# A change to a kernel

A Trainium2 kernel in raw Bass. Each change is traced through the code before it is run; then its result is given, and at the end why.

## The inputs

From the reference program:

~~~python
kernel_name = 'mk_gnn_ffn_d1_gnn_r8_6fe119'
~~~

The reference program's inputs, by name, type and shape:

~~~text
x: float32 [6250, 256]
src: int32 [200000]
dst: int32 [200000]
edge_attr_2: float32 [200000, 2]
L0_gnn_W_forward: float32 [64, 256]
L0_gnn_W_reverse: float32 [64, 256]
L0_gnn_attn_forward: float32 [1, 4, 64]
L0_ffn_gate_w: float32 [256, 16]
L0_ffn_gate_b: float32 [16]
L0_ffn_w1: float32 [16, 256, 512]
L0_ffn_b1: float32 [16, 512]
L0_ffn_w2: float32 [16, 512, 256]
L0_ffn_b2: float32 [16, 256]
L0_ffn_gamma: float32 [256]
L0_ffn_beta: float32 [256]
~~~

## The kernel

This version passes the check below. Parts that the changes do not touch are left out, as marked.

~~~python
from contextlib import ExitStack
import concourse.bass as bass
from concourse import mybir
F32 = mybir.dt.float32
BF16 = mybir.dt.bfloat16
F32R = mybir.dt.float32r
I32 = mybir.dt.int32
U32 = mybir.dt.uint32
ALU = mybir.AluOpType
ACT = mybir.ActivationFunctionType
AX = mybir.AxisListType
ds = bass.ds
P = 128
N = 6250
D = 256
HD = 64
HEADS = 4
NT = -(-N // P)
NP = NT * P
LAST = N - (NT - 1) * P
U = 7
NG = NT // U
TRIPLE = 3
PARTS = [0, 3] + list(range(6, NT, 6)) + [NT]
NPART = len(PARTS) - 1
assert all(p % TRIPLE == 0 for p in PARTS[:-1])
MOST = max(b - a for a, b in zip(PARTS, PARTS[1:]))
assert NG * U == NT and NG % 2 == 1
EDGES = 200000
K = 16
CHUNK = K * P
RING = 2
EARLY = 1
EARLY_SETS = 8
NCH = -(-EDGES // (CHUNK * RING)) * RING
NIT = NCH // RING
W = 16
WSH = 4
UPC = 8
KU = K // UPC
NU = NCH * UPC
UB = NU // 7
FILL = 2
HOT = 2 * FILL
# ... lines 45 to 55 stand in the diff
COLS = HD + HEADS
ROW = 2 * COLS
NCB = NCH // 2
assert NCB <= P and UB <= P and UB * 7 == NU
# ... lines 60 to 65 left out
assert LEAST >= 6 and NT == 2 * (LEAST - 4) + NT % (LEAST - 4)
NJ = (2 * N + E * (P - 1)) // P + 1
# ... lines 68 to 70 left out
assert LISTED < NG and (2 * LISTED * U * P - E * (P - 1)) // P >= FIRST
# ... lines 72 to 79 left out
def after(eng, sem, count):
    if isinstance(count, int) and count <= 0:
        return
    eng.wait_ge(sem, count)
def settle(eng, turns):
    eng.sem_inc(turns, 1)
# ... lines 86 to 105 left out
def build(nc, x, edge, src_hot, src_hot_t, dst, attr, w_fwd, w_rev, w_fwd_t, w_rev_t, attn_t, gate_w, gate_b,
          w1, b1, w2, b2, gamma, beta, out):
    table = nc.dram_tensor("node_table", (NP, ROW), F32).ap()
    keys = nc.dram_tensor("hot_keys", (HOT + NF, P), F32).ap()
    dispatched = nc.dram_tensor("dispatched", (SLOTS, XROW), F32).ap()
    expert_rows = nc.dram_tensor("expert_rows", (2 * NP, D), F32).ap()
    with ExitStack() as whole:
        def tensors(ctx):
            def sb(name, shape, dt=F32):
                return ctx.enter_context(nc.sbuf_tensor(name, shape, dt))
            def ps(name, shape, dt=F32):
                return ctx.enter_context(nc.psum_tensor(name, shape, dt))
            def sem(name):
                return ctx.enter_context(nc.semaphore(name))
            return sb, ps, sem
        sb, _, sem = tensors(whole)
# ... lines 122 to 143 left out
        hot_rows = sem("one_hot_rows_summed")
# ... lines 145 to 148 left out
        with ExitStack() as graph:
# ... lines 150 to 164 left out
            with ExitStack() as nodes:
                node_sb, _, _ = tensors(nodes)
                token_rows = node_sb("token_rows", [P, NT, D])
# ... lines 168 to 170 left out
def stage_edges(nc, tensors, g):
# ... lines 172 to 175 left out
    with ExitStack() as edges:
        esb, _, esem = tensors(edges)
        parts = esb("parts", [P, NT, 2, ROW], F32R)
        assert 2 * ROW >= D
        x_at = NP + W
        assert x_at + NT * D <= HEADS * (NP + W)
        x_rows = g["shared"][:, x_at:x_at + NT * D].rearrange("p (t d) -> p t d", t=NT)
        dst_rel = esb("dst_rel", [P, NCH * K])
        firsts = esb("firsts", [1, NU], I32)
# ... lines 185 to 193 stand in the diff
        s_x, hot_rows, keys = (g[n] for n in ("s_x", "hot_rows", "keys"))
        sources = 2 * NCH * K
        assert 9 * P + 2 * D + sources <= NP + W
        attr_head = g["shared"][:, 9 * P + 2 * D:9 * P + 2 * D + sources].rearrange("p (d c) -> p d c", d=2)
        zeroed = esem("first_sums_zeroed")
        x_zeroed = esem("other_sums_zeroed")
        index = esb("index", [P, RING, 3, K], I32)
        rows = esb("rows", [P, RING, K, ROW])
        chunk_at = 4 * MOST * ROW - EARLY * K * ROW
        assert EARLY_SETS * ROW <= chunk_at and chunk_at + 5 * NCH <= ((RING - EARLY) * K - FILL) * ROW
        index_ready = [esem(f"index_ready{s}") for s in range(RING)]
        gathered = [esem(f"gathered{s}") for s in range(RING)]
        prepared = esem("edges_prepared")
        def gather(pool, s, ks, done):
            for k in ks:
                pool.indirect_dma_start(out=rows[:, s, k, :], out_offset=None, in_=table,
                                        in_offset=bass.IndirectOffsetOnAxis(ap=index[:, s, 0, k:k + 1], axis=0))\
                    .then_inc(done, 16)
        with ExitStack() as ctx:
            sb, ps, sem = tensors(ctx)
            dst_i = dst_rel[:, :].bitcast(I32)
            attn_sb = sb("attn_sb", [HD, HEADS])
            w_all = sb("w_all", [P, KC, ROW])
# ... lines 217 to 224 left out
            spare = g["shared"]
            hot_key = spare[:, 0:3 * P].rearrange("p (b e) -> p b e", b=3)
            hot_late = spare[:, 3 * P:9 * P].rearrange("p (m b e) -> p m b e", m=2, b=3)
# ... lines 228 to 232 left out
            row = [lohi[0:1, 0, :], lohi[0:1, 1, :], behind[0:1, :]]
# ... lines 234 to 245 left out
            s_ident = sem("ident_ready")
# ... lines 247 to 267 left out
            s_init = sem("pool_steps")
            s_hot = sem("one_hot_sources_moved")
            part_of = [max(i for i in range(NPART) if PARTS[i] <= t) for t in range(NT)]
            pairs = -(-NT // 2)
            triples = -(-NT // TRIPLE)
            def pair(q):
                return range(2 * q, min(2 * q + 2, NT))
            def triple(j):
                return range(TRIPLE * j, min(TRIPLE * j + TRIPLE, NT))
            def by_act(j):
                return j % 3 == 2
            def copied(n):
                return (s_tabc[0], n // 3), (s_tabc[1], n - n // 3)
# ... lines 281 to 288 stand in the diff
                a, b = PARTS[i], PARTS[i + 1]
                return dram[a * P:b * P, :].rearrange("(u p) d -> p u d", p=P)
            @block.sync
            def _(sp):
                def load(i):
                    sp.dma_start(x_rows[:, PARTS[i]:PARTS[i + 1], :], rows_of(x, i)).then_inc(s_x[i % 4], 16)
                for d, (nat, tr) in enumerate(((g["w_fwd"], g["w_fwd_t"]), (g["w_rev"], g["w_rev_t"]))):
                    sp.dma_start(w_nat[:, d, :], nat).then_inc(s_w, 16)
                    sp.dma_start(w_all[:, :, d * COLS:d * COLS + HD],
                                 tr.rearrange("(c p) f -> p c f", p=P)).then_inc(s_w, 16)
                sp.dma_start(attn_sb[:, :], g["attn_t"]).then_inc(s_w, 16)
                for i in range(NPART):
                    after(sp, s_x[i % 4], 16 * (i // 4))
                    load(i)
# ... lines 303 to 309 stand in the diff
                sp.dma_start(attr_head, attr).then_inc(s_edge, 16)
                for i in range(NPART):
                    for copies, n in copied_part(i):
# ... lines 313 to 319 stand in the diff
            def _(pool):
                pool.memset(ident[:, :], 0.0).then_inc(s_init, 1)
                pool.wait_ge(s_init, 1)
                pool.affine_select(out=ident[:, :], in_=ident[:, :], compare_op=ALU.not_equal, fill=1.0,
                                   base=0, pattern=[[-1, P]], channel_multiplier=1).then_inc(s_ident, 1)
# ... lines 325 to 330 stand in the diff
                pool.wait_ge(s_hot, 32)
                def clear_x(i):
                    for copies, n in copied_part(i):
# ... lines 334 to 355 stand in the diff
                                       part_of_parts(i, 0).bitcast(F32), ALU.subtract).then_inc(s_init, 1)
                    clear_x(i)
                for i in range(LATE, NPART):
                    clear_x(i)
                for v in range(4):
                    pool.wait_ge(s_stored[v], 16 * ((NPART + 3 - v) // 4))
                pool.wait_ge(s_max, 2 * NPART)
                pool.wait_ge(s_init, parts_done)
                pool.wait_ge(s_low, low_late)
                for s in range(RING):
                    pool.wait_ge(index_ready[s], 16)
                    gather(pool, s, range(KG, K), early_rows)
                for s in range(EARLY + 1):
                    gather(pool, s, range(KG if s < EARLY else EARLY_SETS), gathered[s])
            @block.scalar
            def _(act):
                def copy(q):
                    n = len(pair(q))
                    act.wait_ge(s_xt, q + 1)
                    if q >= 3:
                        act.wait_ge(s_tab, (2 * q - 5) // TRIPLE + 1)
                    act.activation(x_tr[:, q % 3, 0:n, :, :].rearrange("p w c n -> p (w c n)"),
                                   p_xt[:, q % 3, 0:n * D], ACT.Copy).then_inc(s_xtc, 1)
                def table_copy(j):
                    i = part_of[TRIPLE * j]
                    act.wait_ge(s_tab, j + 1)
                    act.wait_ge(s_rstd, i + 1)
                    if i >= 4:
                        act.wait_ge(s_stored[i % 4], 16 * (i // 4))
                        act.wait_ge(s_max, 2 * (i - 3))
                        act.wait_ge(s_init, low_at[i - 4])
                    for t in triple(j):
                        u = t - PARTS[i]
                        m = t % TRIPLE
                        last = act.activation(tab[:, i % 4, u, :], p_tab[:, j % 3, m * ROW:(m + 1) * ROW], ACT.Copy,
                                              scale=rstd[:, i % 4, u:u + 1])
# ... lines 392 to 400 left out
                def high(i):
                    for copies, n in copied_part(i):
                        act.wait_ge(copies, n)
                    act.activation(part_of_parts(i, 0), tab[:, i % 4, 0:PARTS[i + 1] - PARTS[i], :],
                                   ACT.Copy).then_inc(s_part, 1)
# ... lines 406 to 432 left out
                act.wait_ge(s_hot, 48)
# ... lines 434 to 436 left out
            def _(pe):
                pe.wait_ge(s_ident, 1)
# ... lines 439 to 469 left out
                pe.wait_ge(s_ident, 3)
# ... lines 471 to 511 left out
            def _(dve):
# ... lines 513 to 549 left out
                def table_copy(j):
# ... lines 551 to 554 left out
                    if i >= 4:
                        dve.wait_ge(s_stored[i % 4], 16 * (i // 4))
                        dve.wait_ge(s_max, 2 * (i - 3))
                        dve.wait_ge(s_init, low_at[i - 4])
# ... lines 559 to 577 left out
                for i in range(NPART):
                    mine = [j for j in range(PARTS[i] // TRIPLE, -(-PARTS[i + 1] // TRIPLE)) if not by_act(j)]
                    coming = PARTS[i + 3] - PARTS[i + 2] if i + 2 < NPART else 0
# ... lines 581 to 595 left out
                dve.wait_ge(s_max, 2 * NPART)
                dve.tensor_copy(ten[:, 0:8], tab_max[:, :, :].rearrange("p d h -> p (d h)")).then_inc(s_ten, 1)
                for i in range(LATE, NPART):
                    dve.wait_ge(s_part, i + 1)
                    dve.tensor_tensor(part_of_parts(i, 1), tab[:, i % 4, 0:PARTS[i + 1] - PARTS[i], :],
                                      part_of_parts(i, 0).bitcast(F32), ALU.subtract).then_inc(s_low, 1)
# ... lines 602 to 604 left out
                dve.tensor_reduce(lohi[:, 0, :], by_unit, AX.X, ALU.min).then_inc(s_lohi, 1)
                dve.tensor_reduce(lohi[:, 1, :], by_unit, AX.X, ALU.max).then_inc(s_lohi, 1)
# ... lines 607 to 611 left out
                for m, (of, op) in enumerate(((p_xt, ALU.min), (p_tab, ALU.max))):
                    dve.tensor_reduce(lohi_c[0:UB, m, :], of[0:UB, :, :].rearrange("p a (b q) -> p (a b) q", q=P)
                                      [:, 0:7, :], AX.X, op).then_inc(s_lohi, 1)
                dve.wait_ge(s_mp, 2)
                dve.tensor_reduce(ten_max[:, :], p_d[0:10, 0:P], AX.X, ALU.max).then_inc(s_tenc, 1)
                dve.wait_ge(s_mp, 3)
                for m, of in enumerate((p_xt, p_tab)):
                    dve.tensor_copy(row[m][:, 0:4 * UB], of[0:1, 0, 0:4 * UB])
                    dve.tensor_copy(row[m][:, 4 * UB:NU], of[0:1, 1, 0:3 * UB]).then_inc(s_lohi, 1)
                dve.wait_ge(s_lohi, 6)
                by_chunk = [row[m].rearrange("p (c u) -> p c u", u=UPC) for m in range(3)]
                base, most, widest, count, until = (chunk[:, m, :] for m in range(5))
# ... lines 624 to 628 left out
                dve.sem_inc(s_lohi, 1)
# ... lines 630 to 646 left out
                for h, (lo_b, behind_b) in enumerate(((p_a, p_c), (p_b, p_tab[:, 1, :]))):
                    half = slice(h * (NU // 2), (h + 1) * (NU // 2))
                    dve.tensor_tensor(by_unit[:, half, :], by_unit[:, half, :],
                                      lo_b[:, 0:NU // 2].unsqueeze(2).broadcast_to([P, NU // 2, KU]),
                                      ALU.subtract)
# ... lines 652 to 657 left out
                link(dve.tensor_reduce(small[:, 8:9], small[:, 4:8], AX.X, ALU.max))
# ... lines 659 to 661 left out
                dve.wait_ge(s_init, 2)
                dve.tensor_copy(neg_shift[:, :], p_d[:, 2 * P:2 * P + 1]).then_inc(prepared, 1)
        with ExitStack() as ctx:
            sb, ps, sem = tensors(ctx)
            msg = sb("msg", [P, K, MSG])
            hot = sb("hot", [P, K, W], BF16)
            hot_ex = sb("hot_ex", [P, K, HEADS, W])
            raw = sb("raw", [P, K, HEADS])
            score = sb("score", [P, K, HEADS])
            rel_x = sb("rel_x", [P, K])
# ... lines 672 to 687 stand in the diff
            fwd_part = sem("forward_part_ready")
            rev_score = sem("reverse_scores_ready")
            raw_ready = sem("raw_scores_ready")
            msg_ready = sem("messages_ready")
# ... lines 692 to 695 left out
            val_ready = sem("weighted_hot_ready")
            summed = sem("window_summed")
            added = sem("window_added")
            x_hot = sem("extra_hot_ready")
# ... lines 700 to 707 stand in the diff
                for s in range(begun, RING):
                    step(s, s, 0, loaded)
                with eng.Fori(1, NIT - 2) as it:
                    loaded = begin(it)
                    for s in range(RING):
                        step(it * RING + s, s, it, loaded)
                for it in range(NIT - 2, NIT):
                    loaded = begin(it)
                    for s in range(RING):
                        step(it * RING + s, s, it, loaded)
            def final(c):
                return isinstance(c, int) and c == NCH - 1
            def arrived(c, it):
                return 16 * (KG * it + (K_LAST if final(c) else K if whole(it) else KG))
            def whole(it):
                return isinstance(it, int) and it == NIT - 1
            def all_rows(eng, c, s, it):
                eng.wait_ge(gathered[s], arrived(c, it))
                if isinstance(it, int) and it == 0:
                    eng.wait_ge(early_rows, 16 * HOT)
                elif not whole(it):
                    eng.wait_ge(hot_kept, 2 * (fill_of(s, it) + FILL))
            def fill_of(s, it):
                return (it - 1) * HOT + s * FILL
            def coming(s, it, ahead, j):
                t, jt = (s + ahead) % RING, it + (s + ahead) // RING
                if isinstance(jt, int) and not 0 < jt < NIT - 1:
                    return None
                return fill_of(t, jt) + j, t, jt, j
# ... lines 737 to 743 left out
            def sum_units(pe, psum, weighted, units):
                per = K // units
                for k in range(K):
                    u = k // per
                    last = pe.matmul(psum[0:MSG, u * HEADS * W:(u + 1) * HEADS * W], msg[:, k, :],
                                     weighted[:, k, :, :].rearrange("p h w -> p (h w)"),
                                     start=(k % per == 0), stop=(k % per == per - 1))
                return last
            @block.sync
# ... lines 753 to 759 stand in the diff
                    sp.wait_ge(attr_ready, c - RING + 1)
                    sp.dma_start(index[:, s, :, :], edge[c] if isinstance(c, int)
                                 else edge[ds(c, 1)].rearrange("a p m k -> (a p) m k")).then_inc(index_ready[s], 16)
                sp.wait_ge(early_rows, 16 * HOT)
                chunks(sp, lambda it: None, step, RING)
            @block.gpsimd
            def _(pool):
                def step(c, s, it, _):
                    pool.wait_ge(index_ready[s], 16 * (it + 1))
                    after(pool, msg_ready, c - RING + 1)
                    settle(pool, turns)
                    begun = EARLY_SETS if isinstance(c, int) and c == EARLY else 0
                    sets = K_LAST if final(c) else K if whole(it) else KG
# ... lines 773 to 781 left out
                    pool.wait_ge(msg_ready, c)
# ... lines 783 to 785 left out
                chunks(pool, lambda it: None, step, EARLY)
            @block.scalar
            def _(act):
                def step(c, s, it, _):
# ... lines 790 to 810 stand in the diff
                def begin(it):
                    return load_own(pe, extras[:, ds(it * RING, RING)], EXTRA * (MAXWIN + 2))
                def step(c, s, it, loaded):
                    if coming(s, it, 1, 1):
                        fetch(*coming(s, it, 1, 1))
                    pe.wait_ge(msg_ready, c + 1)
                    pe.wait_ge(val_ready, c + 1)
                    after(pe, added, UPC * c)
                    sum_units(pe, p_win[:, :], hot_ex[:, :, :, :], UPC).then_inc(summed, 1)
                    extra_sums(c, loaded[s])
                    if coming(s, it, 2, 0):
                        fetch(*coming(s, it, 2, 0))
                def extra_sums(c, word):
                    with pe.If(word > EXTRA - 1):
                        ahead, = load(pe, before[:, ds(c, 1)], NCH * (MAXWIN + 1))
                        with pe.Fori(0, word >> 13) as j:
                            pe.wait_ge(x_hot, ahead + j + 1)
                            sum_units(pe, p_x, hot_ex[:, :, :, :], 1).then_inc(x_summed, 1)
# ... lines 829 to 844 stand in the diff
                chunks(pe, begin, step)
            @block.vector
            def _(dve):
                def begin(it):
                    return load_own(dve, extras[:, ds(it * RING, RING)], EXTRA * (MAXWIN + 2))
                def first_of(word):
                    return nc.s_assert_within(word & (EXTRA - 1), 0, NP - 1)
                def add_window(psum, node):
                    to = acc[:, :, ds(node, W)]
                    return dve.tensor_tensor(to, to, psum.rearrange("p (h w) -> p h w", h=HEADS), ALU.add)
                def step(c, s, it, loaded):
                    all_rows(dve, c, s, it)
                    dve.wait_ge(attr_ready, c + 1)
                    dve.tensor_tensor(rows[:, s, :, 0:COLS], rows[:, s, :, 0:COLS],
                                      attr_p[:, 0, :].unsqueeze(2).broadcast_to([P, K, COLS]), ALU.mult)\
                       .then_inc(fwd_part, 1)
                    dve.tensor_tensor(p_part[:, :, :], rows[:, s, :, COLS:COLS + HD],
                                      attr_p[:, 1, :].unsqueeze(2).broadcast_to([P, K, HD]), ALU.mult)\
                       .then_inc(rev_part, 1)
# ... lines 864 to 871 stand in the diff
                    dve.tensor_tensor(hot[:, :, :],
                                      dst_rel[:, ds(c * K, K)].unsqueeze(2).broadcast_to([P, K, W]),
                                      iota_p.unsqueeze(1).broadcast_to([P, K, W]), ALU.is_equal)\
                       .then_inc(hot_ready, 1)
                    dve.wait_ge(fwd_part, c + 1)
                    dve.wait_ge(rev_score, c + 1)
                    dve.tensor_tensor(raw[:, :, :], rows[:, s, :, HD:COLS], rev_p, ALU.add).then_inc(raw_ready, 1)
# ... lines 879 to 886 stand in the diff
                    dve.tensor_tensor(run_max[:, 0:real, :], run_max[:, 0:real, :], score[:, 0:real, :], ALU.max)\
                       .then_inc(max_taken, 1)
                    dve.wait_ge(rev_part, c + 1)
                    after(dve, summed, c)
                    dve.tensor_tensor(msg[:, :, 0:HD], rows[:, s, :, 0:HD], p_part[:, :, :], ALU.add)\
                       .then_inc(msg_ready, 1)
                    dve.wait_ge(hot_ready, c + 1)
                    dve.wait_ge(exp_ready, c + 1)
                    dve.tensor_tensor(
                        hot_ex[:, :, :, :],
                        hot[:, :, :].unsqueeze(2).broadcast_to([P, K, HEADS, W]),
# ... lines 898 to 931 stand in the diff
                    for u in range(UPC):
                        after(dve, added, c * UPC + u)
                        add_window(p_win[0:MSG, u * HEADS * W:(u + 1) * HEADS * W], words[u])\
                            .then_inc(added, 1)
                def extra_windows(c, s, word):
                    with dve.If(word > EXTRA - 1):
                        ahead, = load(dve, before[:, ds(c, 1)], NCH * (MAXWIN + 1))
                        dve.wait_ge(summed, c + 1)
                        here = dst_rel[:, ds(c * K, K)]
                        dve.tensor_scalar(rel_x[:, :], here, float(W), FAR, ALU.is_lt, ALU.mult)
# ... lines 942 to 945 left out
                        dve.tensor_tensor(rel_x[:, :].rearrange("p (u k) -> p u k", u=UPC),
                                          rel_x[:, :].rearrange("p (u k) -> p u k", u=UPC),
                                          behind[:, ds(c * UPC, UPC)].unsqueeze(2).broadcast_to([P, UPC, KU]),
                                          ALU.add)
                        dve.drain()
                        with dve.Fori(0, word >> 13) as j:
                            dve.tensor_tensor(hot[:, :, :],
                                              rel_x[:, :].unsqueeze(2).broadcast_to([P, K, W]),
                                              iota_x[:, :].unsqueeze(1).broadcast_to([P, K, W]), ALU.is_equal)
                            dve.drain()
                            dve.tensor_tensor(
                                hot_ex[:, :, :, :],
                                hot[:, :, :].unsqueeze(2).broadcast_to([P, K, HEADS, W]),
                                ex_p.unsqueeze(3).broadcast_to([P, K, HEADS, W]), ALU.mult)\
                               .then_inc(x_hot, 1)
                            dve.tensor_scalar(iota_x[:, :], iota_x[:, :], float(W), None, ALU.add)
                            dve.wait_ge(x_summed, ahead + j + 1)
                            node = nc.s_assert_within(first_of(word) + j * W, 0, NP - 1)
                            add_window(p_x[0:MSG, :], node)
# ... lines 965 to 976 stand in the diff
def stage_nodes(nc, tensors, g):
    block = g["block"]
    token_rows, expert_f, expert_of_tile, row_of_tile, more_turns, run_end, pad_row, dispatched = (
        g[n] for n in ("token_rows", "expert_f", "expert_of_tile", "row_of_tile", "more_turns", "run_end",
# ... lines 981 to 985 left out
    G = 2 * U
    GB = 4
    GROUPS = [(0, GB), (GB, U)]
    with ExitStack() as ctx:
        brief, ps, sem = tensors(ctx)
# ... lines 991 to 1011 left out
        takes = sb("takes", [P, E, G], BF16)
# ... lines 1013 to 1015 left out
        place = sb("place", [P, E, G])
        slot_f = sb("slot_f", [P, G])
        slot_i = sb("slot_i", [P, 2, G], I32)
        spare = sb("spare", [P, E * NT + (2 + E) * NJ])
# ... lines 1020 to 1082 left out
        def _(sp):
            sp.dma_start(gate_w_sb[:, :, :], g["gate_w"].rearrange("(c p) e -> p c e", p=P)).then_inc(s_in, 16)
            sp.dma_start(gate_b_sb[:, :], g["gate_b"].partition_broadcast(P)).then_inc(s_in, 16)
            sp.wait_ge(g["hot_rows"], NF - HOT)
# ... lines 1087 to 1095 left out
            sp.wait_ge(s_st, NT)
# ... lines 1097 to 1101 left out
        def _(pool):
            pool.memset(earlier[:, :], 1.0).then_inc(s_c2, 1)
            pool.memset(pad_expert[:, :], float(E)).then_inc(s_c2, 1)
# ... lines 1105 to 1109 left out
            pool.iota(iota_e[:, :], pattern=[[1, E]], base=0, channel_multiplier=0,
                      allow_small_or_imprecise_dtypes=True).then_inc(s_c, 1)
            pool.wait_ge(s_c2, 3)
            pool.affine_select(out=earlier[:, :], in_=earlier[:, :], compare_op=ALU.is_gt, fill=0.0,
                               base=0, pattern=[[1, P]], channel_multiplier=-1).then_inc(s_c, 1)
            for pad in (pad_expert, pad_far):
                pool.affine_select(out=pad[:, :], in_=pad[:, :], compare_op=ALU.is_ge, fill=0.0,
                                   base=-LAST, pattern=[[0, 1]], channel_multiplier=1).then_inc(s_c, 1)
            pool.wait_ge(s_hm, 1)
            pool.memset(restart[:, :, :], 1.0).then_inc(s_c2, 1)
            for tile, n, by, rows in ((iota_m, NT, P, 0), (iota_j, NJ, 1, 0), (region, E, CAP, 0), (token, U, P, 1)):
                pool.iota(tile[:, :], pattern=[[by, n]], base=0, channel_multiplier=rows,
                          allow_small_or_imprecise_dtypes=True).then_inc(s_c, 1)
            pool.iota(total[:, :, 0], pattern=[[CAP, E]], base=0, channel_multiplier=0,
                      allow_small_or_imprecise_dtypes=True).then_inc(s_c, 1)
# ... lines 1125 to 1137 left out
        def _(act):
            act.wait_ge(s_top, 1)
            act.activation(eps4[:, :], top4[:, :], ACT.Exp, bias=neg_shift[0:HEADS, 0:1]).then_inc(s_eps, 1)
            def stage(i, a, b):
                for u in range(a, b):
                    t = i * U + u
                    after(act, s_gt, t - reuse(u, GB, U) + 1)
                    act.activation(staged[:, u % GB, :, :], acc[:, :, ds(t * P, P)], ACT.Copy).then_inc(s_st, 1)
            def totals(i):
                act.wait_ge(s_pre, i + 1)
                after(act, s_slot, STEPS * i)
                act.activation(total[:, :, 1:1 + G], p_n[:, 1, 0:E * G].rearrange("p (e g) -> p e g", g=G),
                               ACT.Copy).then_inc(s_tot, 1)
# ... lines 1151 to 1158 left out
            def normalised(i, v, k):
                act.wait_ge(s_rc, 2 * i + 2)
                after(act, sent[v], 16 * G * k)
                for u in range(U):
                    act.activation(xn[:, v, u, 0:D], tile_row(token_rows, i * U + u), ACT.Identity,
                                   bias=nmr[:, u:u + 1], scale=rstd[:, u:u + 1]).then_inc(s_nm, 1)
# ... lines 1165 to 1248 left out
        def _(dve):
# ... lines 1250 to 1256 left out
            dve.tensor_reduce(top4[:, :], p_s[0:HEADS, 0:P], AX.X, ALU.max).then_inc(s_top, 1)
# ... lines 1258 to 1443 left out
def stage_experts(nc, tensors, g):
# ... lines 1445 to 1451 left out
    with ExitStack() as ctx:
        sb, ps, sem = tensors(ctx)
# ... lines 1454 to 1462 left out
        back = sb("back", [P, R5, 1], I32)
# ... lines 1464 to 1467 left out
        p_x = ps("p_x4", [P, 2, 512])
# ... lines 1469 to 1505 left out
        def load(eng, of, i, first, n, most=E - 1):
# ... lines 1507 to 1509 left out
        def _(pool):
# ... lines 1511 to 1543 left out
            pool.wait_ge(s_xb, NT)
            pool.sem_inc(returned, 1)
        @block.sync
        def _(sp):
# ... lines 1548 to 1553 left out
            def fetch_rows(j, r, row):
# ... lines 1555 to 1557 left out
                sp.dma_start(xs[:, r, :], dispatched[ds(row, P), :]).then_inc(s_xs[r], 16)
# ... lines 1559 to 1563 left out
                    state["row"] = load(sp, row_of_tile, i, AHEAD, 1 if last else R5, E * CAP)
# ... lines 1565 to 1572 left out
            def padding():
                sp.wait_ge(g["run_known"], 1)
                sp.wait_ge(g["constants"], CONSTANTS)
                for e in range(0, E, 4):
                    ends = nc.values_load_multi_w_load_instructions(
                        run_end[:, e:e + 4], engines=[sp.engine], min_val=0, max_val=SLOTS - P)[1]
                    for end in ends:
                        sp.dma_start(dispatched[ds(end, P), :], pad_row[:, :]).then_inc(padded, 16)
# ... lines 1581 to 1673 left out
        def _(dve):
# ... lines 1675 to 1711 left out
            def step(j, r, i, last):
                if behind(r, last, 1):
                    e, = load(dve, expert_of_tile, i, r, 1)
                else:
                    e, coming = load(dve, expert_of_tile, i, r, 2)
# ... lines 1717 to 1722 left out
    with ExitStack() as ctx:
        sb, ps, sem = tensors(ctx)
        gamma = sb("gamma", [P, D])
        LOADED, STORED, KEPT, SUMS = 3, 2, 4, 4
# ... lines 1727 to 1793 left out
        def _(act):
# ... lines 1795 to 1810 left out
            for n in range(count):
# ... lines 1812 to 1814 left out
                for t in tiles[n]:
                    u = t - spots[n]
                    after(act, s_gm, t - KEPT + 1)
                    act.activation(p_norm[:, t % KEPT, 0:D], y0[:, n % LOADED, u, :], ACT.Identity,
                                   bias=nmr[:, n % 2, u:u + 1], scale=rstd[:, n % 2, u:u + 1]).then_inc(s_nm, 1)
# ... lines 1820 to 1822 left out
        def _(pool):
# ... lines 1824 to 1829 left out
            for n in range(count):
                if n + 1 < count:
                    add_rows(n + 1)
                for t in tiles[n]:
                    row = out_rows[:, n % STORED, t - spots[n], :]
                    pool.wait_ge(s_gm, t + 1)
                    pool.tensor_tensor(row, row, tile_row(token_rows, t), ALU.add).then_inc(s_f, 1)
# ... lines 1837 to 1892 left out
def tile_row(rows, t, at=0, n=D):
# ... lines 1894 to 1939 left out
~~~

## The check

Each version is built for the chip and then run in the instruction-level simulator with its race detector on. The run must end, and the outputs must be finite and agree with the reference within bounds. A version can fail by a data race, a semaphore race, a deadlock, NaN or inf, wrong values, a read of memory that it has not written, or a refusal by the build. The simulator fills memory that was never written with NaN and refuses most reads of bytes that still belong to an earlier tile.

## Change 1, to the kernel above

~~~diff
--- before.py
+++ after.py
@@ -45,11 +45,13 @@
 NF = HOT * (NIT - 1)
 KG = K - FILL
 K_LAST = -(-(EDGES - (NCH - 1) * CHUNK) // P)
-GP = -(-NT // 3)
-HALF = -(-GP // 2)
-ORDER = list(range(HALF)) + list(range(NT - 2 * GP, GP)) + list(range(HALF, NT - 2 * GP))
+PLACES = 7
+GP = NT // PLACES
+assert GP * PLACES == NT
+assert 4 < PLACES <= 8
+KEYED = 18
 EXTRA = 8192
-assert HOT == FILL * RING and FILL == 2 and EARLY < RING and NF % 3 == 0 and HALF <= NT - 2 * GP and UPC * HEADS * W <= 512
+assert HOT == FILL * RING and FILL == 2 and EARLY < RING and NF % 3 == 0 and UPC * HEADS * W <= 512
 assert K_LAST > EARLY_SETS
 MAXWIN = NP // W
 MSG = HD + 1
@@ -185,9 +187,10 @@
         extras = esb("extras", [1, NCH], I32)
         before = esb("before", [1, NCH], I32)
         behind = esb("behind", [P, NU])
-        third = esb("third", [P, 3, NF])
+        place = esb("place", [P, NF])
+        place_no = esb("place_no", [P, PLACES])
         key = esb("key", [P, RING, FILL, P])
-        onehot = esb("onehot", [P, GP, P], F32R)
+        onehot = esb("onehot", [P, FILL, GP, P], F32R)
         group_first = esb("group_first", [P, GP])
         key_ready = [esem(f"keys_loaded{s}") for s in range(RING)]
         early_rows = esem("early_rows_gathered")
@@ -281,8 +284,8 @@
             def copied_part(i):
                 return copied(-(-PARTS[i + 1] // TRIPLE))
             LATE = NPART - 3
-            low_at = {i: 13 + i for i in range(LATE)}
-            parts_done, low_late = 12 + LATE, NPART - LATE
+            low_at = {i: KEYED + 1 + i for i in range(LATE)}
+            parts_done, low_late = KEYED + LATE, NPART - LATE
             def part_of_parts(i, m):
                 return parts[:, PARTS[i]:PARTS[i + 1], m, :]
             def rows_of(dram, i):
@@ -303,7 +306,7 @@
                     if i == 1:
                         sp.dma_start(hot_key[0:NF // 3, :, :].bitcast(I32),
                                      g["src_hot"].rearrange("(a b) p -> a b p", b=3)).then_inc(s_hot, 16)
-                        sp.dma_start(third[:, 0, :].bitcast(I32), g["src_hot_t"]).then_inc(s_hot, 16)
+                        sp.dma_start(place[:, :].bitcast(I32), g["src_hot_t"]).then_inc(s_hot, 16)
                 sp.dma_start(dst_i[:, :], dst).then_inc(s_edge, 16)
                 for s in range(RING):
                     sp.dma_start(index[:, s, :, :], edge[s]).then_inc(index_ready[s], 16)
@@ -313,7 +316,7 @@
                         sp.wait_ge(copies, n)
                     sp.dma_start(rows_of(table, i), tab[:, i % 4, 0:PARTS[i + 1] - PARTS[i], :])\
                       .then_inc(s_stored[i % 4], 16)
-                sp.wait_ge(s_init, 12)
+                sp.wait_ge(s_init, KEYED)
                 sp.dma_start(keys[HOT:HOT + NF, :].rearrange("(a b) p -> a b p", b=3), hot_key[0:NF // 3, :, :]).then_inc(s_hot, 16)
                 sp.wait_ge(s_hot, 48)
             @block.gpsimd
@@ -325,6 +328,8 @@
                 pool.memset(ones[:, :], 1.0).then_inc(s_ident, 1)
                 pool.iota(iota_w[:, :], pattern=[[1, W]], base=0, channel_multiplier=0,
                           allow_small_or_imprecise_dtypes=True).then_inc(s_ident, 1)
+                pool.iota(place_no[:, :], pattern=[[GP * P, PLACES]], base=0, channel_multiplier=0,
+                          allow_small_or_imprecise_dtypes=True).then_inc(s_ident, 1)
                 pool.iota(group_first[:, :], pattern=[[P, GP]], base=0, channel_multiplier=1,
                           allow_small_or_imprecise_dtypes=True).then_inc(s_ident, 1)
                 pool.memset(g["shared"][0:MSG, x_at + NT * D:HEADS * (NP + W)], 0.0).then_inc(s_init, 1)
@@ -334,22 +339,25 @@
                         pool.wait_ge(copies, n)
                     pool.memset(x_rows[0:MSG, PARTS[i]:PARTS[i + 1], :], 0.0).then_inc(x_zeroed, 1)
                 source = hot_key[0:NF // 3, :, :]
-                late = [hot_late[0:NF // 3, m, :, :] for m in range(2)]
+                late = hot_late[0:NF // 3, 0, :, :]
+                rest, step = (spare[:, 6 * P + m * NF:6 * P + (m + 1) * NF] for m in range(2))
                 pool.tensor_copy(source, source.bitcast(I32)).then_inc(s_init, 1)
-                pool.tensor_copy(third[:, 0, :], third[:, 0, :].bitcast(I32)).then_inc(s_init, 1)
-                pool.wait_ge(s_init, 4)
-                for m in range(2):
-                    pool.tensor_scalar(late[m], source, float((m + 1) * GP * P), float(GP * P), ALU.is_ge, ALU.mult)\
-                        .then_inc(s_init, 1)
-                for m in range(2):
-                    pool.tensor_scalar(third[:, m + 1, :], third[:, 0, :], float((m + 1) * GP * P), None, ALU.is_ge)\
-                        .then_inc(s_init, 1)
-                pool.wait_ge(s_init, 8)
-                pool.tensor_tensor(source, source, late[0], ALU.subtract).then_inc(s_init, 1)
-                pool.tensor_scalar(third[:, 0, :], third[:, 1, :], -1.0, 1.0, ALU.mult, ALU.add).then_inc(s_init, 1)
-                pool.wait_ge(s_init, 10)
-                pool.tensor_tensor(source, source, late[1], ALU.subtract).then_inc(s_init, 1)
-                pool.tensor_tensor(third[:, 1, :], third[:, 1, :], third[:, 2, :], ALU.subtract).then_inc(s_init, 1)
+                pool.tensor_copy(rest, place[:, :].bitcast(I32)).then_inc(s_init, 1)
+                n = 4
+                pool.wait_ge(s_init, n)
+                pool.tensor_copy(place[:, :], rest).then_inc(s_init, 1)
+                for much in (4, 2, 1):
+                    for of, by in ((source, late), (rest, step)):
+                        pool.tensor_scalar(by, of, float(much * GP * P), float(much * GP * P), ALU.is_ge, ALU.mult)\
+                            .then_inc(s_init, 1)
+                    n += 2 + (much == 4)
+                    pool.wait_ge(s_init, n)
+                    for of, by in ((source, late), (rest, step)):
+                        pool.tensor_tensor(of, of, by, ALU.subtract).then_inc(s_init, 1)
+                    n += 2
+                    pool.wait_ge(s_init, n)
+                pool.tensor_tensor(place[:, :], place[:, :], rest, ALU.subtract).then_inc(s_init, 1)
+                assert n + 1 == KEYED
                 for i in range(LATE):
                     pool.wait_ge(s_part, i + 1)
                     pool.tensor_tensor(part_of_parts(i, 1), tab[:, i % 4, 0:PARTS[i + 1] - PARTS[i], :],
@@ -672,16 +680,19 @@
             iota_x = sb("iota_x", [P, W])
             p_part = ps("p_part", [P, K, HD])
             p_win = ps("p_win", [P, 512])
-            p_hot = ps("p_hot", [P, FILL, 512])
-            p_x = p_hot[:, 0, TRIPLE * ROW:TRIPLE * ROW + HEADS * W]
+            p_hot = ps("p_hot", [P, FILL, 2, 512])
             p_dve = ps("p_dve", [P, 512])
-            p_attr = ps("p_attr", [P, 512])
-            p_ex = ps("p_ex", [P, 512])
-            iota_p = p_dve[:, 0:W]
-            rev_p = p_dve[:, W:W + K * HEADS].rearrange("p (k h) -> p k h", k=K)
-            group_p = p_dve[:, W + K * HEADS:W + K * HEADS + GP]
-            attr_p = p_attr[:, 0:2 * K].rearrange("p (d k) -> p d k", d=2)
-            ex_p = p_ex[:, 0:K * HEADS].rearrange("p (k h) -> p k h", k=K)
+            small_at = [0]
+            def in_small(n):
+                small_at[0] += n
+                assert small_at[0] <= 512
+                return p_dve[:, small_at[0] - n:small_at[0]]
+            iota_p = in_small(W)
+            rev_p = in_small(K * HEADS).rearrange("p (k h) -> p k h", k=K)
+            group_p = in_small(GP)
+            attr_p = in_small(2 * K).rearrange("p (d k) -> p d k", d=2)
+            ex_p = in_small(K * HEADS).rearrange("p (k h) -> p k h", k=K)
+            p_x = in_small(HEADS * W)
             turns = sem("pool_turns")
             attr_ready = sem("edge_weights_ready")
             rev_part = sem("reverse_part_ready")
@@ -700,8 +711,6 @@
             x_summed = sem("extra_window_summed")
             s_iota = sem("iota_in_psum")
             hot_built = sem("one_hot_ready")
-            hot_half = sem("one_hot_first_half_used")
-            hot_third = sem("one_hot_rows_first_third")
             hot_kept = sem("one_hot_rows_kept")
             def chunks(eng, begin, step, begun=0):
                 loaded = begin(0)
@@ -753,7 +762,7 @@
             def _(sp):
                 def step(c, s, it, _):
                     if not whole(it):
-                        sp.wait_ge(hot_built, 2 * FILL * (c - 1))
+                        sp.wait_ge(hot_built, FILL * (c - 1))
                         sp.dma_start(key[:, s, :, :], keys[ds(c * FILL, FILL), :].partition_broadcast(P))\
                           .then_inc(key_ready[s], 16)
                     after(sp, gathered[s], 16 * KG * it)
@@ -790,21 +799,12 @@
                     after(act, msg_ready, c)
                     act.wait_ge(index_ready[s], 16 * (it + 1))
                     act.activation(attr_p, index[:, s, 1:3, :].bitcast(F32), ACT.Copy).then_inc(attr_ready, 1)
-                    if coming(s, it, 1, 0):
-                        keep_first(c + 1, *coming(s, it, 1, 0))
                     act.wait_ge(score_ready, c + 1)
                     after(act, val_ready, c)
                     act.activation(ex_p, score[:, :, :], ACT.Exp, bias=neg_shift[:, 0:1])\
                        .then_inc(exp_ready, 1)
-                    if coming(s, it, 1, 1):
-                        keep_first(c + 1, *coming(s, it, 1, 1))
-                def keep_first(c, f, s, it, j):
-                    act.wait_ge(hot_rows, f + 1)
-                    after(act, msg_ready, c - RING + 1)
-                    act.activation(rows[:, s, KG + j, :], p_hot[:, j, 0:ROW], ACT.Copy, scale=third[:, 0, ds(f, 1)])\
-                       .then_inc(hot_third, 1)
                 act.wait_ge(prepared, 1)
-                act.wait_ge(s_init, 12)
+                act.wait_ge(s_init, KEYED)
                 chunks(act, lambda it: None, step)
             @block.tensor
             def _(pe):
@@ -829,16 +829,13 @@
                         pe.nop()
                 def fetch(f, s, it, j):
                     after(pe, hot_kept, 2 * (f - FILL + 1))
-                    for gr in ORDER:
-                        if gr in (0, ORDER[HALF]):
-                            pe.wait_ge(hot_built, 2 * (HOT + f) + 1 + (gr > 0))
-                        width = len(range(gr, NT, GP))
+                    pe.wait_ge(hot_built, HOT + f + 1)
+                    for gr in range(GP):
                         for m in range(2):
-                            last = pe.matmul(p_hot[:, j, 0:width * ROW], onehot[:, gr, :],
-                                             parts[:, gr:NT:GP, m, :], start=(gr == 0 and m == 0),
-                                             stop=(gr == ORDER[-1] and m == 1))
-                        if gr == HALF - 1:
-                            last.then_inc(hot_half, 1)
+                            for d in range(2):
+                                last = pe.matmul(p_hot[:, j, d, 0:PLACES * COLS], onehot[:, j, gr, :],
+                                                 parts[:, gr:NT:GP, m, d * COLS:(d + 1) * COLS],
+                                                 start=(gr == 0 and m == 0), stop=(gr == GP - 1 and m == 1))
                     last.then_inc(hot_rows, 1)
                 pe.wait_ge(s_init, parts_done)
                 pe.wait_ge(s_low, low_late)
@@ -864,8 +861,6 @@
                     dve.tensor_tensor(rev_p, rows[:, s, :, COLS + HD:ROW],
                                       attr_p[:, 1, :].unsqueeze(2).broadcast_to([P, K, HEADS]), ALU.mult)\
                        .then_inc(rev_score, 1)
-                    if coming(s, it, 1, 1):
-                        second_half(*coming(s, it, 1, 1))
                     if isinstance(c, int) and c == 0:
                         dve.wait_ge(s_iota, 1)
                     after(dve, val_ready, c)
@@ -879,8 +874,6 @@
                     dve.wait_ge(raw_ready, c + 1)
                     dve.scalar_tensor_tensor(out=score[:, :, :], in0=raw[:, :, :], scalar=0.2, in1=raw[:, :, :],
                                              op0=ALU.mult, op1=ALU.max).then_inc(score_ready, 1)
-                    if coming(s, it, 1, 0):
-                        keep_others(*coming(s, it, 1, 0))
                     dve.wait_ge(score_ready, c + 1)
                     after(dve, max_taken, c)
                     real = K_LAST if final(c) else K
@@ -898,34 +891,31 @@
                         ex_p.unsqueeze(3).broadcast_to([P, K, HEADS, W]), ALU.mult)\
                        .then_inc(val_ready, 1)
                     extra_windows(c, s, loaded[s])
+                    if coming(s, it, 1, 0):
+                        keep(*coming(s, it, 1, 0))
                     if coming(s, it, 1, 1):
-                        keep_others(*coming(s, it, 1, 1))
+                        keep(*coming(s, it, 1, 1))
                     if coming(s, it, 2, 0):
-                        first_half(*coming(s, it, 2, 0))
-                        second_half(*coming(s, it, 2, 0))
+                        build_hot(*coming(s, it, 2, 0))
                     finish(c)
                     if coming(s, it, 2, 1):
-                        first_half(*coming(s, it, 2, 1))
-                def first_half(f, s, it, j):
+                        build_hot(*coming(s, it, 2, 1))
+                def build_hot(f, s, it, j):
                     dve.wait_ge(key_ready[s], 16 * it)
-                    after(dve, hot_half, f)
-                    build_hot(s, j, 0, HALF)
-                def second_half(f, s, it, j):
-                    after(dve, hot_rows, f)
-                    build_hot(s, j, HALF, GP)
-                def build_hot(s, j, a, b):
-                    dve.tensor_tensor(onehot[:, a:b, :],
-                                      key[:, s, j, :].unsqueeze(1).broadcast_to([P, b - a, P]),
-                                      group_p[:, a:b].unsqueeze(2).broadcast_to([P, b - a, P]), ALU.is_equal)\
+                    after(dve, hot_rows, f - FILL + 1)
+                    dve.tensor_tensor(onehot[:, j, :, :],
+                                      key[:, s, j, :].unsqueeze(1).broadcast_to([P, GP, P]),
+                                      group_p.unsqueeze(2).broadcast_to([P, GP, P]), ALU.is_equal)\
                        .then_inc(hot_built, 1)
-                def keep_others(f, s, it, j):
-                    dve.wait_ge(hot_third, f + 1)
-                    row = rows[:, s, KG + j, :]
-                    for m in range(1, 3):
-                        after(dve, hot_kept, 2 * f + m - 1)
-                        dve.scalar_tensor_tensor(out=row, in0=p_hot[:, j, m * ROW:(m + 1) * ROW],
-                                                 scalar=third[:, m, ds(f, 1)], in1=row, op0=ALU.mult, op1=ALU.add)\
-                           .then_inc(hot_kept, 1)
+                def keep(f, s, it, j):
+                    dve.wait_ge(hot_rows, f + 1)
+                    found = p_hot[:, j, :, 0:PLACES * COLS].rearrange("p d (v c) -> p d v c", v=PLACES)
+                    dve.scalar_tensor_tensor(
+                        out=found, in0=place_no[:, :].unsqueeze(1).unsqueeze(3).broadcast_to([P, 2, PLACES, COLS]),
+                        scalar=place[:, ds(f, 1)], in1=found, op0=ALU.is_equal, op1=ALU.mult).then_inc(hot_kept, 1)
+                    dve.wait_ge(hot_kept, 2 * f + 1)
+                    dve.tensor_reduce(rows[:, s, KG + j, :].rearrange("p (d c) -> p d c", d=2),
+                                      found.rearrange("p d v c -> p d c v"), AX.X, ALU.add).then_inc(hot_kept, 1)
                 def finish(c):
                     words = load_own(dve, firsts[:, ds(c * UPC, UPC)], NP - 1)
                     dve.wait_ge(summed, c + 1)
@@ -965,12 +955,12 @@
                             dve.drain()
                         dve.nop()
                 dve.memset(msg[:, :, HD:MSG], 1.0)
-                dve.sem_inc(hot_built, 2 * HOT)
+                dve.sem_inc(hot_built, HOT)
                 dve.tensor_copy(iota_p, iota_w[:, :]).then_inc(s_iota, 1)
-                dve.wait_ge(s_ident, 4)
+                dve.wait_ge(s_ident, 5)
                 dve.tensor_copy(group_p, group_first[:, :]).then_inc(s_iota, 1)
                 dve.wait_ge(s_iota, 2)
-                dve.wait_ge(s_init, 12)
+                dve.wait_ge(s_init, KEYED)
                 dve.wait_ge(zeroed, 1)
                 dve.wait_ge(x_zeroed, NPART)
                 chunks(dve, begin, step)
~~~

### Trace

1. The hunks, in order.
- Constants: PLACES=7, GP=NT/7, KEYED=18; ORDER and HALF go.
- SBUF: `third` becomes `place` and `place_no`; `onehot` becomes [P, FILL, GP, P].
- `low_at` and `parts_done` shift to KEYED.
- Sync: loads `place` and waits `s_init` at KEYED.
- Pool: one more iota on `s_ident`; a new reduction by 4, 2, 1 over `source` and `rest`.
- PSUM: `p_hot` is [P,2,2,512]; `attr_p`, `ex_p` and `p_x` move into `p_dve`.
- `hot_half` and `hot_third` go; the key wait changes to `FILL * (c - 1)`.
- ACT: `keep_first` goes.
- PE: `fetch` takes 7 groups × 2 parts × 2 halves.
- DVE: `build_hot` and `keep` replace the half builds and `keep_others`; the starting count of `hot_built` is HOT, and the `s_ident` wait is 5.

2. Sizes. NT=49, GP=7, GP·P=896, COLS=68, PLACES·COLS=476, within 512. NCH=98, NIT=49, NF=192. PSUM: `p_part` takes 4 KiB (2 banks), `p_win` 1, `p_hot` 8 KiB (4), `p_dve` 1, so exactly 8 banks. `in_small` sums 16+64+7+32+64+64=247, below 512. SBUF shrinks: `onehot` from 8704 to 7168 bytes, `third` from 2304 to 796 for its replacements. Space closes.

3. Do the key counts reach 18? The passing wait of 4 follows the two copies, so n=4. The copy to `place` gives 5; for much=4 two scalars give 7, and n=7; two subtracts give 9. Then 11, 13, 15, 17. The final subtract gives 18, and `n + 1 == KEYED` holds. `low_at[0]=19` is the first low part. `rest` is overwritten only after count 7, which includes the copy that reads it. `rest` and `step` occupy 768..1151 of `spare`, while `late` occupies 384..767 and attributes begin beyond 1152. No overlap. The bytes of `place` are loaded before `s_hot` 32.

4. Does the arithmetic pick the right row? A source below 6272 is reduced modulo 896; `place` holds 896·v and `place_no` holds 896·v. `group_first` is 128·gr+p. `parts[:, gr:NT:GP]` has v-th tile gr+7v, so the node is 896v+128gr+p. Correct. All values are integers below 2^24.

5. Are the new operands legal? The moving operand is [P,7,68], 476 columns into one bank. Each (j,d) has its own bank, so `start` at gr=0,m=0 for each d clears only its own bits. In `keep`, in0 is SBUF, in1 and out are PSUM: one PSUM tensor input, fp32 output. The broadcast is [P,2,7,68], the same shape as `found`. The reduce reads [P,2,68,7] and writes [P,2,68]. `hot_kept` at 2f+1 orders the reduce behind the product. Shapes close.

6. `s_ident`: 1, 2, iota_w 3, place_no 4, group_first 5. DVE waits 5 before copying `group_first`, which also covers `place_no`. PE's wait of 3 still means iota_w is complete. Closed.

7. The hot-row pipeline. At c=0 DVE builds f=0 before `finish(0)` and f=1 after it. PE fetches f=0 at the end of step 0, needing HOT+1=5; `sem_inc` gave 4 and the build gives 5. At c=1 PE fetches f=1 (count 6), sums, then fetches f=2. DVE keeps f=0 and f=1, waiting for `hot_rows` 1 and 2, then builds f=2, whose wait is `hot_rows` 1. `finish(1)` waits for sums that PE issued before fetch f=2. No cycle. In a middle iteration the same offsets hold: fetch(1,1) needs the build from the previous step and `hot_kept` 2(f-1), given by the previous step's keeps. At it=NIT-2, two ahead has jt=NIT-1 and `coming` returns None; at NIT-1 all are None. The end closes.

8. Key slots. The load for chunk c replaces chunk c-2, whose last f is 2c-7. Its build takes the count to 4+2c-6=2(c-1), exactly the new wait. `onehot[:, j]` reuse waits `hot_rows >= f-1`, so f-2 is complete. Both close.

9. Is writing `rows[:, s, KG+j]` by DVE in `keep` safe? The slot's previous reader is the message of c-1; `finish(c-1)` waited on `summed`, which PE gives only after `msg_ready`. Pool gathers touch k below KG. The next step's `all_rows` waits for 2(f+FILL) counts. Closed.

10. Who touches the `p_dve` bank now? DVE reads `iota_p`, `group_p`, `rev_p`, `attr_p`, `ex_p` and `p_x`, and writes `rev_p`; ACT writes `attr_p` and `ex_p`; PE writes `p_x`. The PSUM page of the Trainium skill says that two engines in one bank and quadrant at once collide even at disjoint columns, and that the guard must be by bank.

11. Can ACT's exp collide? It waits `score_ready` c+1. After that, DVE does `run_max` in SBUF and the message from `rows` and `p_part`, then waits `exp_ready` c+1 before it reads `ex_p`. The exp also waits `val_ready` c, and DVE's earlier `rev_p` reads led to `raw_ready` and so to the score. `p_x` of the previous chunk is drained by `x_summed` before DVE moves on. This write is separated.

12. Can ACT's attribute copy collide? In step c+1 ACT runs `after(act, msg_ready, c + 1)` in effect, waits `index_ready`, then writes `attr_p`. The message of chunk c releases it. DVE, immediately after that message, waits `hot_ready` and `exp_ready` c+1 and runs `hot_ex = hot * ex_p`, 1024 elements per partition, reading `ex_p` in the same bank. With c=0: ACT has finished exp 0, the index of chunk 1 was loaded in the earlier phase (count 16), and `msg_ready`=1 starts both the ACT write and the DVE read. No semaphore orders them. Columns differ (87..118 against 119..182), all partitions and the bank are shared.

13. Does a later wait save it? `val_ready` is waited by ACT only before exp, after the attribute copy. `build_hot` reading `group_p` is likewise unordered with that copy, as is PE's `p_x` sum in a chunk with extra windows. Formerly `attr_p` lay in bank `p_attr` and `ex_p` in `p_ex`, so these pairs used different banks; the byte-level semaphores were enough then and are not now.

14. Does `start` of the `p_x` group harm the others' data? It clears bits and not data, and the other regions are written by ACT and DVE, which ignore the bits. Values are intact.

15. Weighing. Counts, arithmetic, space and slot reuse all close. The one open fault is the bank shared by ACT's `attr_p` write and DVE's `ex_p` read. It is met at chunk 0 to 1, both accesses being released by the same message. Byte ranges are disjoint, so a detector working by bytes alone would miss it; a bank check reports it. The forecast is a PSUM bank conflict, with a pass as the alternative.

Verdict before the run: it fails with a data race (chance of passing: 37 in 100).

### Result

The version was refused by the build.

~~~text
AssertionError: scalar_tensor_tensor: in0 lowers to [[7, 128], [0, 2], [1, 7], [0, 68]], which has 3 free dimensions of more than one element; the compiler back end takes at most two besides the partition dimension (contiguous dimensions merge: slice or rearrange the operand so that they do, or issue one scalar_tensor_tensor per outer index) (the compiler back end: "ScalarTensorTensor instruction requires 2D or 3D inputs")
  line 966, in _: chunks(dve, begin, step)
  line 718, in chunks: step(s, s, 0, loaded)
  line 895, in step: keep(*coming(s, it, 1, 0))
  line 913, in keep: dve.scalar_tensor_tensor(
~~~

## Trying a fix

The message names in0 of the scalar_tensor_tensor in `keep`. `place_no[:, :].unsqueeze(1).unsqueeze(3).broadcast_to([P, 2, PLACES, COLS])` lowers, behind its partition pair [7, 128], to [0, 2], [1, 7] and [0, 68]. The steps 0, 1 and 0 cannot merge, so three free dimensions remain where two are allowed. Step 5 of the trace compared the shapes and the memory of the operands, but not this limit. The change brought the line in; the old `keep_others` used flat rows. A repair has to drop the outer dimension. One product for each half d leaves [1, 7], [0, 68], while `found[:, d, :, :]` is one run of 476. Only the second product may count, so that `hot_kept` still rises by two per f and its waits hold. The other printed scalar_tensor_tensor, on `score`, has flat operands.

~~~diff
--- before.py
+++ after.py
@@ -911,7 +911,9 @@
                     dve.wait_ge(hot_rows, f + 1)
                     found = p_hot[:, j, :, 0:PLACES * COLS].rearrange("p d (v c) -> p d v c", v=PLACES)
-                    dve.scalar_tensor_tensor(
-                        out=found, in0=place_no[:, :].unsqueeze(1).unsqueeze(3).broadcast_to([P, 2, PLACES, COLS]),
-                        scalar=place[:, ds(f, 1)], in1=found, op0=ALU.is_equal, op1=ALU.mult).then_inc(hot_kept, 1)
+                    for d in range(2):
+                        last = dve.scalar_tensor_tensor(
+                            out=found[:, d, :, :], in0=place_no[:, :].unsqueeze(2).broadcast_to([P, PLACES, COLS]),
+                            scalar=place[:, ds(f, 1)], in1=found[:, d, :, :], op0=ALU.is_equal, op1=ALU.mult)
+                    last.then_inc(hot_kept, 1)
                     dve.wait_ge(hot_kept, 2 * f + 1)
                     dve.tensor_reduce(rows[:, s, KG + j, :].rearrange("p (d c) -> p d c", d=2),
~~~

Each product now has two free dimensions at most, and the counts of `hot_kept` are unchanged. The second product's increment also covers the first, as with the paired copies into `row[m]`. The reduce still reads three free dimensions, [2, 68, 7], and could meet a limit of its own. The larger risk is the bank of `p_dve`, where ACT's `attr_p` write and DVE's `ex_p` read are unordered, as steps 12 and 13 found. A pass is slightly likelier than not. Chance of passing: 54 in 100.

The patched version was refused by the build.

~~~text
ValueError: Tensor name 'place' already used (TensorDebugInfo(tensor_name='place', format='NC', shape=VecI64([128, 192])))
  line 1929, in kernel: build(nc, **given, out=out)
  line 171, in build: stage_nodes(nc, tensors, locals())
  line 1008, in stage_nodes: place = sb("place", [P, E, G])
  line 117, in sb: return ctx.enter_context(nc.sbuf_tensor(name, shape, dt))
~~~

### A second try, on top of the first

The limit on in0 is gone: the build now reaches `stage_nodes`, where a clash it had hidden shows. Shape [128, 192] in the message is [P, NF], the change's `esb("place", [P, NF])`; line 1008 asks for `sb("place", [P, E, G])`. The `edges` scope is closed by then, yet its name stays taken. The old `third` did not clash. A repair has to give the change's tensor another name string; `stage_nodes` is untouched. `place_no` gets the same prefix, as left-out lines may hold its name too. One fault waits behind the build: steps 12 and 13 found ACT's `attr_p` write and DVE's `ex_p` read unordered in one bank. SBUF has no such rule and `p_hot` leaves no bank free, so both go to SBUF.

~~~diff
--- before.py
+++ after.py
@@ -188,6 +188,6 @@
         before = esb("before", [1, NCH], I32)
         behind = esb("behind", [P, NU])
-        place = esb("place", [P, NF])
-        place_no = esb("place_no", [P, PLACES])
+        place = esb("hot_place", [P, NF])
+        place_no = esb("hot_place_no", [P, PLACES])
         key = esb("key", [P, RING, FILL, P])
         onehot = esb("onehot", [P, FILL, GP, P], F32R)
@@ -691,6 +691,6 @@
             rev_p = in_small(K * HEADS).rearrange("p (k h) -> p k h", k=K)
             group_p = in_small(GP)
-            attr_p = in_small(2 * K).rearrange("p (d k) -> p d k", d=2)
-            ex_p = in_small(K * HEADS).rearrange("p (k h) -> p k h", k=K)
+            attr_p = sb("edge_weights_now", [P, 2, K])[:, :, :]
+            ex_p = sb("edge_exps_now", [P, K, HEADS])[:, :, :]
             p_x = in_small(HEADS * W)
             turns = sem("pool_turns")
~~~

The new names occur nowhere in the printed code, so the clash closes. The two SBUF tensors take 128 and 256 bytes per partition, less than the 1536 that `onehot` alone gave up, and keep their semaphores. `p_dve` is then touched by DVE and, only between `x_hot` and `x_summed`, by PE. What remains is the untested run itself: the counts of `hot_kept` and `hot_built` and the reduce over seven places, which the trace closed. A pass is likelier than not. Chance of passing: 73 in 100.

The patched version passed the check.

The run confirms that the refusals are cured for the check and that counts, values and reduce hold; it did not run on a chip. No run had `attr_p` and `ex_p` in `p_dve`, so that hunk is not proven needed. It gives up the change's packing of both into `p_dve`. The prefix on `place_no` guesses at left-out lines. Neither repair was the only one, as "has to" in the tries suggests. Renaming the tensor in `stage_nodes` would also have ended the name clash, and a `place_no` that stores each value COLS times would also have left in0 two free dimensions.

## Why change 1 failed

The first rule comes from the message: `scalar_tensor_tensor` takes at most two free dimensions of more than one element, counted after contiguous ones merge. The removed `keep_others` used plain `ROW`-wide rows, so the limit never arose there.

The second refusal shows another rule: a tensor name stays used for the whole kernel, even after the `ExitStack` that held the tensor has closed. Before the change the printed code had only one tensor of the name at fault, the one in `stage_nodes`.

On a chip. The build refuses this version, so no program exists and nothing reaches a chip.

The trace in hindsight. Step 5 went wrong. It closed with "The broadcast is [P,2,7,68], the same shape as `found`" and "Shapes close": equal logical shapes were taken as legality, and the lowered pairs of in0 were never written out. The `tensor_tensor` that forms `hot_ex` takes `hot` with three free dimensions and passes, so the limit cannot be carried over from another instruction.

Step 1 lists the new tensor `place`, but no step compared the new names with those of the other stages, although `sb("place", [P, E, G])` is printed.

Step 15 inherits both gaps when it speaks of one open fault. That fault, in steps 10 to 13, is sound by the printed semaphores: after `msg_ready`, the `attr_p` write of ACT and the `ex_p` read of DVE are unordered and share the `p_dve` bank. No run tested it: the build refused both versions that had it. The patched version does not have it, because `attr_p` and `ex_p` lie in SBUF. Step 9 is too wide where it says "Pool gathers touch k below KG": the early gathers take `range(KG, K)`, and `step` takes K sets where `whole(it)` holds and `final(c)` does not. `coming` returns None for both iterations, so the conclusion of step 9 holds.

Step 10 leaves out DVE's writes of `iota_p` and `group_p` before `chunks`. No printed wait orders them against ACT's first attribute copy, so they are further cases of the same bank fault.

The counts of steps 2, 3, 7 and 8 recount correctly.

To carry over. When a change adds a `scalar_tensor_tensor` or alters one of its operands, by a broadcast, a slice or a rearrangement, write out each operand's lowered [step, count] pairs, merge the contiguous ones and count the free dimensions left; a matching logical shape, or a three-dimension `tensor_tensor` that passes, does not settle it. Then look up each new tensor name in all stages of the kernel, closed scopes included.
